# Mixer schedule: new positions for the x-row transposes, the within-chunk products, the second silu and the FFN input transposes

A Trainium2 kernel in raw Bass, reviewed for correctness before it was run.

## The reference

~~~python
import numpy as np
import jax
import jax.numpy as jnp
def _softmax(x, axis=-1):
    return jax.nn.softmax(x, axis=axis)
def _gelu(x):
    return jax.nn.gelu(x, approximate=True)
def _silu(x):
    return jax.nn.silu(x)
def _sigmoid(x):
    return jax.nn.sigmoid(x)
def _layernorm(x, axis=-1, eps=1e-05):
    m = jnp.mean(x, axis=axis, keepdims=True)
    v = jnp.var(x, axis=axis, keepdims=True)
    return (x - m) / jnp.sqrt(v + eps)
def _scatter_add(tgt, idx, src, axis=0):
    return tgt.at[idx].add(src)
def _segment_sum(src, seg, n):
    return jax.ops.segment_sum(src, seg, n)
kernel_name = 'mk_macaron_d1_jaxref_r4_623bad'
def setup_inputs(seed: int=0):
    np.random.seed(seed)
    _w = jnp.asarray
    def _L0_attn_setup():
        import jax, jax.numpy as jnp
        import numpy as np
        from jax import lax
        HIDDEN = 512
        INTER = 1024
        NHEADS = 64
        HEADDIM = INTER // NHEADS
        STATE = 128
        NGROUPS = 1
        CONVK = 4
        CHUNK = 64
        CONV_DIM = INTER + 2 * NGROUPS * STATE
        EPS = 1e-05
        DT_MIN, DT_MAX = (0.0, 100.0)
        def _segsum(x):
            l = x.shape[-1]
            xx = jnp.broadcast_to(x[..., None], x.shape + (l,))
            m1 = jnp.tril(jnp.ones((l, l), bool), -1)
            s = jnp.cumsum(jnp.where(m1, xx, 0.0), axis=-2)
            m2 = jnp.tril(jnp.ones((l, l), bool), 0)
            return jnp.where(m2, s, -jnp.inf)
        key = jax.random.key(seed)
        ks = jax.random.split(key, 4)
        B, S = (1, 1024)
        std = 0.02
        return {'hidden_states': jax.random.normal(ks[0], (B, S, HIDDEN), jnp.float32), 'in_proj_w': jax.random.normal(ks[1], (INTER + CONV_DIM + NHEADS, HIDDEN), jnp.float32) * std, 'conv_w': jax.random.normal(ks[2], (CONV_DIM, 1, CONVK), jnp.float32) * std, 'conv_b': jnp.zeros((CONV_DIM,), jnp.float32), 'dt_bias': jnp.ones((NHEADS,), jnp.float32), 'A_log': jnp.log(jnp.arange(1, NHEADS + 1, dtype=jnp.float32)), 'D': jnp.ones((NHEADS,), jnp.float32), 'norm_w': jnp.ones((INTER,), jnp.float32), 'out_proj_w': jax.random.normal(ks[3], (HIDDEN, INTER), jnp.float32) * std}
    _L0_attn_in = _L0_attn_setup()
    def _L0_ffn_setup():
        import jax, jax.numpy as jnp
        import numpy as np
        HIDDEN = 512
        INTER = 2048
        SCALE = 64.0
        def fwht(x):
            orig_shape = x.shape
            n = orig_shape[-1]
            x = x.reshape(-1, n)
            h = 1
            while h < n:
                x = x.reshape(-1, n // (2 * h), 2, h)
                a, b = (x[:, :, 0, :], x[:, :, 1, :])
                x = jnp.stack([a + b, a - b], axis=2).reshape(-1, n)
                h *= 2
            return (x / jnp.sqrt(jnp.asarray(n, x.dtype))).reshape(orig_shape)
        key = jax.random.key(seed)
        ks = jax.random.split(key, 8)
        inp = jax.random.normal(ks[0], (4, 512, HIDDEN), dtype=jnp.float32)
        SU_ug = jnp.where(jax.random.bernoulli(ks[1], 0.5, (HIDDEN,)), 1.0, -1.0).astype(jnp.float32)
        SU_dp = jnp.where(jax.random.bernoulli(ks[2], 0.5, (INTER,)), 1.0, -1.0).astype(jnp.float32)
        Wscale_ug = jax.random.uniform(ks[3], (2 * INTER,), jnp.float32, 0.5, 1.5)
        Wscale_dp = jax.random.uniform(ks[4], (HIDDEN,), jnp.float32, 0.5, 1.5)
        W_up = jax.random.normal(ks[5], (INTER, HIDDEN), dtype=jnp.float32) * 0.02
        W_gate = jax.random.normal(ks[6], (INTER, HIDDEN), dtype=jnp.float32) * 0.02
        W_down = jax.random.normal(ks[7], (HIDDEN, INTER), dtype=jnp.float32) * 0.02
        return {'input': inp, 'SU_ug': SU_ug, 'SU_dp': SU_dp, 'Wscale_ug': Wscale_ug, 'Wscale_dp': Wscale_dp, 'W_up': W_up, 'W_gate': W_gate, 'W_down': W_down}
    _L0_ffn_in = _L0_ffn_setup()
    _d = {'L0_attn_hidden_states': _L0_attn_in['hidden_states'], 'L0_attn_in_proj_w': _L0_attn_in['in_proj_w'], 'L0_attn_conv_w': _L0_attn_in['conv_w'], 'L0_attn_conv_b': _L0_attn_in['conv_b'], 'L0_attn_dt_bias': _L0_attn_in['dt_bias'], 'L0_attn_A_log': _L0_attn_in['A_log'], 'L0_attn_D': _L0_attn_in['D'], 'L0_attn_norm_w': _L0_attn_in['norm_w'], 'L0_attn_out_proj_w': _L0_attn_in['out_proj_w'], 'L0_ffn_SU_ug': _L0_ffn_in['SU_ug'], 'L0_ffn_SU_dp': _L0_ffn_in['SU_dp'], 'L0_ffn_Wscale_ug': _L0_ffn_in['Wscale_ug'], 'L0_ffn_Wscale_dp': _L0_ffn_in['Wscale_dp'], 'L0_ffn_W_up': _L0_ffn_in['W_up'], 'L0_ffn_W_gate': _L0_ffn_in['W_gate'], 'L0_ffn_W_down': _L0_ffn_in['W_down']}
    _x0 = _d['L0_attn_hidden_states']
    _d['L0_attn_hidden_states'] = jax.random.normal(jax.random.fold_in(jax.random.key(seed), 1), (4, 512, 512), dtype=_x0.dtype)
    del _x0
    return _d
def reference(L0_attn_hidden_states, L0_attn_in_proj_w, L0_attn_conv_w, L0_attn_conv_b, L0_attn_dt_bias, L0_attn_A_log, L0_attn_D, L0_attn_norm_w, L0_attn_out_proj_w, L0_ffn_SU_ug, L0_ffn_SU_dp, L0_ffn_Wscale_ug, L0_ffn_Wscale_dp, L0_ffn_W_up, L0_ffn_W_gate, L0_ffn_W_down):
    def _L0_attn_ref(hidden_states, in_proj_w, conv_w, conv_b, dt_bias, A_log, D, norm_w, out_proj_w):
        import jax, jax.numpy as jnp
        import numpy as np
        from jax import lax
        HIDDEN = 512
        INTER = 1024
        NHEADS = 64
        HEADDIM = INTER // NHEADS
        STATE = 128
        NGROUPS = 1
        CONVK = 4
        CHUNK = 64
        CONV_DIM = INTER + 2 * NGROUPS * STATE
        EPS = 1e-05
        DT_MIN, DT_MAX = (0.0, 100.0)
        def _segsum(x):
            l = x.shape[-1]
            xx = jnp.broadcast_to(x[..., None], x.shape + (l,))
            m1 = jnp.tril(jnp.ones((l, l), bool), -1)
            s = jnp.cumsum(jnp.where(m1, xx, 0.0), axis=-2)
            m2 = jnp.tril(jnp.ones((l, l), bool), 0)
            return jnp.where(m2, s, -jnp.inf)
        Bsz, S, _ = hidden_states.shape
        proj = hidden_states @ in_proj_w.T
        gate, xBC, dt = jnp.split(proj, [INTER, INTER + CONV_DIM], axis=-1)
        xBC_t = xBC.transpose(0, 2, 1)
        xBC_t = lax.conv_general_dilated(xBC_t, conv_w, (1,), [(CONVK - 1, 0)], dimension_numbers=('NCH', 'OIH', 'NCH'), feature_group_count=CONV_DIM)
        xBC = jax.nn.silu((xBC_t + conv_b[None, :, None]).transpose(0, 2, 1))
        x, Bmat, Cmat = jnp.split(xBC, [INTER, INTER + NGROUPS * STATE], axis=-1)
        A = -jnp.exp(A_log.astype(jnp.float32))
        dt = jnp.clip(jax.nn.softplus(dt + dt_bias), DT_MIN, DT_MAX)
        x = x.reshape(Bsz, S, NHEADS, HEADDIM).astype(jnp.float32)
        Bmat = jnp.tile(Bmat.reshape(Bsz, S, NGROUPS, STATE).astype(jnp.float32), (1, 1, NHEADS // NGROUPS, 1))
        Cmat = jnp.tile(Cmat.reshape(Bsz, S, NGROUPS, STATE).astype(jnp.float32), (1, 1, NHEADS // NGROUPS, 1))
        pad = (CHUNK - S % CHUNK) % CHUNK
        D_res = D[..., None] * jnp.pad(x, ((0, 0), (0, pad), (0, 0), (0, 0)))
        x = x * dt[..., None]
        Adt = A * dt
        def chunk(t):
            t = jnp.pad(t, ((0, 0), (0, pad)) + ((0, 0),) * (t.ndim - 2))
            return t.reshape(t.shape[0], -1, CHUNK, *t.shape[2:])
        x_c, A_c, B_c, C_c = (chunk(x), chunk(Adt), chunk(Bmat), chunk(Cmat))
        A_c = A_c.transpose(0, 3, 1, 2)
        A_cum = jnp.cumsum(A_c, axis=-1)
        L = jnp.exp(_segsum(A_c))
        G = jnp.einsum('bclhn,bcshn->bclsh', C_c, B_c)
        M = G * L.transpose(0, 2, 3, 4, 1)
        Y_diag = jnp.einsum('bclsh,bcshp->bclhp', M, x_c)
        decay_states = jnp.exp(A_cum[..., -1:] - A_cum)
        B_decay = B_c * decay_states.transpose(0, 2, 3, 1)[..., None]
        states = jnp.einsum('bclhn,bclhp->bchpn', B_decay, x_c)
        states = jnp.concatenate([jnp.zeros_like(states[:, :1]), states], axis=1)
        decay_chunk = jnp.exp(_segsum(jnp.pad(A_cum[..., -1], ((0, 0), (0, 0), (1, 0)))))
        new_states = jnp.einsum('bhzj,bjhpn->bzhpn', decay_chunk, states)
        states = new_states[:, :-1]
        state_decay_out = jnp.exp(A_cum).transpose(0, 2, 3, 1)
        Y_off = jnp.einsum('bclhn,bchpn->bclhp', C_c, states) * state_decay_out[..., None]
        y = (Y_diag + Y_off).reshape(Bsz, -1, NHEADS, HEADDIM) + D_res
        y = y[:, :S].reshape(Bsz, S, INTER)
        y = y * jax.nn.silu(gate)
        var = jnp.mean(jnp.square(y), axis=-1, keepdims=True)
        y = y * lax.rsqrt(var + EPS) * norm_w
        return y @ out_proj_w.T
    def _L0_ffn_ref(input, SU_ug, SU_dp, Wscale_ug, Wscale_dp, W_up, W_gate, W_down):
        import jax, jax.numpy as jnp
        import numpy as np
        HIDDEN = 512
        INTER = 2048
        SCALE = 64.0
        def fwht(x):
            orig_shape = x.shape
            n = orig_shape[-1]
            x = x.reshape(-1, n)
            h = 1
            while h < n:
                x = x.reshape(-1, n // (2 * h), 2, h)
                a, b = (x[:, :, 0, :], x[:, :, 1, :])
                x = jnp.stack([a + b, a - b], axis=2).reshape(-1, n)
                h *= 2
            return (x / jnp.sqrt(jnp.asarray(n, x.dtype))).reshape(orig_shape)
        n = SU_ug.shape[0]
        x = input.reshape(-1, n)
        x = fwht(x * SU_ug) / SCALE
        x_up = x @ W_up.T * (Wscale_ug[:INTER] * SCALE)
        x_gate = x @ W_gate.T * (Wscale_ug[INTER:] * SCALE)
        x = jax.nn.silu(x_gate) * x_up
        x = fwht(x * SU_dp) / SCALE
        x = x @ W_down.T * (Wscale_dp * SCALE)
        return x.reshape(input.shape)
    x = L0_attn_hidden_states
    x = x + 0.5 * _L0_ffn_ref(_layernorm(x, axis=-1), L0_ffn_SU_ug, L0_ffn_SU_dp, L0_ffn_Wscale_ug, L0_ffn_Wscale_dp, L0_ffn_W_up, L0_ffn_W_gate, L0_ffn_W_down)
    x = x + _L0_attn_ref(_layernorm(x, axis=-1), L0_attn_in_proj_w, L0_attn_conv_w, L0_attn_conv_b, L0_attn_dt_bias, L0_attn_A_log, L0_attn_D, L0_attn_norm_w, L0_attn_out_proj_w)
    x = x + 0.5 * _L0_ffn_ref(_layernorm(x, axis=-1), L0_ffn_SU_ug, L0_ffn_SU_dp, L0_ffn_Wscale_ug, L0_ffn_Wscale_dp, L0_ffn_W_up, L0_ffn_W_gate, L0_ffn_W_down)
    return x
_drawn_inputs = setup_inputs
def setup_inputs(seed=0):
    import zlib
    import numpy as np
    out = dict(_drawn_inputs(seed))
    spreads = {'L0_attn_conv_b': (0.0, 0.1),
     'L0_attn_dt_bias': (1.0, 0.2),
     'L0_attn_D': (1.0, 0.2),
     'L0_attn_norm_w': (1.0, 0.2)}
    factors = {}
    for name, (base, spread) in spreads.items():
        noise = np.random.default_rng([zlib.crc32(name.encode()), seed]).standard_normal(out[name].shape)
        drawn = base * np.exp(spread * noise) if base else spread * noise
        out[name] = jnp.asarray(drawn.astype(out[name].dtype))
    for name, factor in factors.items():
        out[name] = (out[name] * factor).astype(out[name].dtype)
    return out
~~~

## The kernel before

This version passed the check below.

Parts that the change does not touch are left out, as marked.

~~~python
from contextlib import ExitStack
import math
import numpy as np
import concourse.bass as bass
from concourse import mybir
F32 = mybir.dt.float32
F32R = mybir.dt.float32r
ALU = mybir.AluOpType
ACT = mybir.ActivationFunctionType
P = 128
BATCH, SEQ, HID = 4, 512, 512
TOK = BATCH * SEQ
NT = TOK // P
KH = HID // P
FF = 2048
CH = 256
NC = FF // CH
FB = FF // P
TPG = 512 // P
INTER, STATE, HEADS, HDIM = 1024, 128, 64, 16
NB = INTER // P
HPB = P // HDIM
NIN = 2 * NB + 3
BI_B, BI_C, BI_DT = 2 * NB, 2 * NB + 1, 2 * NB + 2
NCK = SEQ // P
EPS = 1e-5
C_H, C_I4, C_I2, C_END = 0, P, 2 * P, 2 * P + HEADS
_c = np.cumsum([0, KH, FB, 1, 1, NB, 40, 10, NB, HID]).tolist()
P_SUG, P_SUD, P_ALOG, P_DTB, P_D, P_CW, P_CB, P_NW, P_WDP, P_END = _c
PASSES = ((0, 0), (0, 1), (1, 0))
# ... lines 31 to 48 left out
def program(nc, x, wug, wsc, wdn, win, wout, cst, par, out):
    ug_s = nc.dram_tensor("ug_split", [NC, P, 2 * KH * 2 * CH], F32, kind="Internal").ap()
    dn_s = nc.dram_tensor("dn_split", [NC, P, 2 * 2 * HID], F32, kind="Internal").ap()
    in_s = nc.dram_tensor("in_split", [NIN + 1, P, 2 * HID], F32, kind="Internal").ap()
    out_s = nc.dram_tensor("out_split", [NB, P, 2 * HID], F32, kind="Internal").ap()
    mid_s = nc.dram_tensor("down_half", [FB, P, HID], F32, kind="Internal").ap()
    cum_m = nc.dram_tensor("cum_move", [NB, 2 * HPB, SEQ], F32, kind="Internal").ap()
    cum_s = nc.dram_tensor("cum_stay", [2, SEQ // 64, HEADS, 64], F32, kind="Internal").ap()
    with ExitStack() as ctx:
        res = ctx.enter_context(nc.sbuf_tensor("res", [P, NT, HID], F32))
        cs = ctx.enter_context(nc.sbuf_tensor("cs", [P, C_END], F32))
        pr = ctx.enter_context(nc.sbuf_tensor("pr", [P, P_WDP], F32))
        sug = ctx.enter_context(nc.sbuf_tensor("sug", [P, KH], F32))
        sud = ctx.enter_context(nc.sbuf_tensor("sud", [P, FB], F32))
        acol = ctx.enter_context(nc.sbuf_tensor("acol", [P, 1], F32))
        i2r = ctx.enter_context(nc.sbuf_tensor("i2r", [P, HEADS], F32R))
        ones = ctx.enter_context(nc.sbuf_tensor("ones", [P, P], F32))
        xn = ctx.enter_context(nc.sbuf_tensor("xn", [P, TPG, HID], F32))
        with nc.sbuf_tensor("raw", [P, 2, KH, 2 * CH], F32) as raw:
            pass
        fxT = ctx.enter_context(nc.sbuf_tensor("fxT", [P, 2, KH, SEQ], F32R))
        with nc.sbuf_tensor("draw", [P, 2, 2, HID], F32) as draw:
            pass
        wi = [ctx.enter_context(nc.sbuf_tensor(f"wi{i}", [P, 2, KH, P], F32R)) for i in range(2)]
        with nc.sbuf_tensor("last", [P, 2, HID], F32) as last:
            pass
        with nc.sbuf_tensor("parts", [P, 3, 2, HID], F32R) as parts:
            pass
        wj = [ctx.enter_context(nc.sbuf_tensor(f"wj{i}", [P, 2, KH, P], F32R)) for i in range(3)]
        xT = ctx.enter_context(nc.sbuf_tensor("xT", [P, 2, KH, SEQ], F32R))
        sc = ctx.enter_context(nc.sbuf_tensor("sc", [P, NC, 4], F32))
        gate = ctx.enter_context(nc.semaphore("gate"))
        projected = ctx.enter_context(nc.semaphore("projected"))
        wi_full = [ctx.enter_context(nc.semaphore(f"wi_full{i}")) for i in range(2)]
        wj_full = [ctx.enter_context(nc.semaphore(f"wj_full{i}")) for i in range(3)]
        banks = [ctx.enter_context(nc.psum_tensor(f"bank{i}", [P, 512], F32)) for i in range(8)]
# ... lines 85 to 121 left out
def begin(nc, s, x, wug, wsc, wdn, win, wout, cst, par, ug_s, dn_s, in_s, out_s, mid_s):
# ... lines 123 to 125 left out
    UNITS = 2 * NC
    PQ = P // FB
# ... lines 128 to 143 left out
    with ExitStack() as ctx:
        def sb(name, shape, dt=F32):
            return ctx.enter_context(nc.sbuf_tensor(f"b_{name}", shape, dt))
        def sem(name):
            return ctx.enter_context(nc.semaphore(f"b_{name}"))
# ... lines 149 to 168 left out
        U, D, T = banks[0:4], banks[4:8], banks[6:8]
        H, I = cs[:, C_H:C_H + P], cs[:, C_I4:C_I4 + P]
# ... lines 171 to 180 left out
        def copies(i):
            return len([n for n in range(i) if not by_vector(n)])
        def scaled_before(i):
            return len([n for n in range(i) if by_vector(n)])
# ... lines 185 to 207 left out
        def low_done(eng, m):
            if 0 <= m <= NIN:
                eng.wait_ge(s_mlo, m + 1)
            elif m > NIN:
                eng.wait_ge(s_mlv, m - NIN)
        block = ctx.enter_context(nc.Block())
        @block.sync
        def _(sp):
            def fetch(c):
                if c >= 4:
                    sp.wait_ge(s_pl, halves["ug", c - 2, KH - 1][0] + 1)
                elif c >= 2:
                    sp.wait_ge(s_tm, turns["ug", c - 2, KH - 1] + 1)
                sp.dma_start(raw[:, c % 2].rearrange("p k n -> p (k n)"), wug[c]).then_inc(s_fr[c % 2], 16)
            def fetch_down(c):
                if c >= 3:
                    sp.wait_ge(s_pl, halves["dn", c - 2, 1][0] + 1)
                elif c >= 2:
                    sp.wait_ge(s_tm, turns["dn", c - 2, 1] + 1)
                sp.dma_start(draw[:, c % 2], mid_s[2 * c:2 * c + 2].rearrange("a p n -> p a n")).then_inc(s_dr[c % 2], 16)
# ... lines 228 to 270 left out
            for i in range(FB):
                if i < 4:
                    sp.wait_ge(s_gp, i + 1)
                elif by_vector(i):
                    sp.wait_ge(s_gv, scaled_before(i) + 1)
                else:
# ... lines 277 to 314 left out
        def _(pool):
            def butterflies(c, second):
                r = raw[:, c % 2]
                if not second:
                    pool.wait_ge(s_fr[c % 2], 16 * (c // 2 + 1))
                    wait(pool, s_fb, 4 * (c - 1))
# ... lines 321 to 355 left out
        def _(pe):
# ... lines 357 to 366 left out
            def turn(key, after=0):
# ... lines 368 to 371 left out
                if key[:2] == ("x", 3):
                    pe.wait_ge(*((s_sil, 2 * UNITS - 1 + k) if k < 2 else (s_h, 2 * UNITS - 3 + k)))
                elif i >= 10:
                    pe.wait_ge(s_tl, i - 1)
                elif i >= 8:
                    group_free(FB - 10 + i)
                elif i >= 4:
                    pe.wait_ge(s_tl, i - 3)
                to = turn_bank(key)
                if kind == "x":
                    pe.wait_ge(s_row, TPG * c + k + 1)
                    for n in range(KH):
                        ins = pe.transpose(to[:, ck(n)], xn[:, k, ck(n)], I)
                elif key in halves:
                    n, slot, _ = halves[key]
                    pe.wait_ge(s_pl, n + 1)
                    for h in range(2):
                        ins = pe.matmul(to[:], Hr[:], parts[:, slot, h, :], start=(h == 0), stop=(h == 1))
                elif kind == "ug":
                    pe.wait_ge(*((s_fb, 4 * c) if c else (s_b0, 4)))
                    ins = pe.matmul(to[:], H, raw[:, c % 2, k, :], start=True, stop=True)
# ... lines 393 to 472 left out
        def _(act):
# ... lines 474 to 476 left out
            def turn(key):
# ... lines 478 to 480 left out
                if kind == "x":
                    ins = act.copy(turned[c][:, 0, :, ck(k)], frm.rearrange("p (k n) -> p k n", k=KH))
                elif kind == "ug":
                    if k == 0:
                        wait(act, s_us, 16 * (c - 1))
# ... lines 486 to 491 left out
            def rows(c, ts=range(TPG)):
# ... lines 493 to 495 left out
                for t in ts:
                    at = TPG * (0, 1, 1, 0)[c] + t
                    act.activation(xn[:, t, :], res[:, TPG * (0, 1, 2, 0)[c] + t, :], ACT.Identity,
                                   bias=mv[:, 1, at:at + 1], scale=mv[:, 3, at:at + 1]).then_inc(s_row, 1)
            def silu(n, j):
                act.wait_ge(s_u, 4 * n + j + 1)
                wait(act, s_h, 2 * n - 1 + j)
# ... lines 503 to 546 left out
            for n in range(UNITS - 1):
                keys = unit_turns(n)
                silu(n, 0)
                if n == 0:
                    group(11)
                    group(13)
                for key in keys[0]:
                    turn(key)
                silu(n, 1)
                if n == 0:
                    group(15)
# ... lines 558 to 569 left out
                high_blocks(n)
            silu(UNITS - 1, 0)
            silu(UNITS - 1, 1)
            high_blocks(UNITS - 1)
            rows(3, (0, 1))
# ... lines 575 to 580 left out
        def _(dve):
# ... lines 582 to 589 left out
            def turn(key):
# ... lines 591 to 593 left out
                if kind == "x":
                    ins = dve.tensor_tensor(turned[c][:, 1, :, ck(k)], frm.rearrange("p (k n) -> p k n", k=KH),
                                            turned[c][:, 0, :, ck(k)].bitcast(F32), ALU.subtract)
                elif kind == "ug":
                    to = wu[c % 2]
                    ins = dve.scalar_tensor_tensor(to[:, 1, k, :], frm, sug[:, k:k + 1], to[:, 0, k, :].bitcast(F32),
# ... lines 600 to 724 left out
def mixer(nc, s, ug_s, dn_s, wsc, in_s, out_s, cum_m, cum_s, out):
# ... lines 726 to 728 left out
    LCONV = 2 + NB
    LGATE = 1 + NB
    QL = 64
    NK = SEQ // QL
    NS = NK - 1
    NPC = SEQ // P
    QUADS = HPB // 2
    ROWS = 2 * HPB + 2 * NK
    NEVER = float(2 ** 80)
    HALF = P // 2
    NPAIR = NB // 2
    ITEMS = BATCH + 2
    order = [BI_DT, BI_B, BI_C] + [i for b in range(NB) for i in (NB + b, b)]
    with ExitStack() as ctx:
        def sb(name, shape, dt=F32):
            return ctx.enter_context(nc.sbuf_tensor(f"m_{name}", shape, dt))
        def sem(name):
            return ctx.enter_context(nc.semaphore(f"ms_{name}"))
# ... lines 747 to 760 left out
        L = sb("L", [P, 2, 4, SEQ])
# ... lines 762 to 779 left out
        PB, A, Y, X, S, F = banks[0], banks[1], banks[2], banks[3], banks[4:6], banks[6:8]
        O = S[0]
        I = cs[:, C_I4:C_I4 + P]
# ... lines 783 to 827 left out
        def _(sp):
# ... lines 829 to 876 left out
            for q in range(ITEMS):
                mix, more, other = q < BATCH, q < BATCH - 1, q < ITEMS - 1
                m0 = NIN * q + 3
                for b in range(NB):
                    at, end = NC * q + b, b == NB - 1
                    if not mix:
                        if 4 * at + 5 < 4 * NC * ITEMS:
                            load_up(4 * at + 5)
# ... lines 885 to 890 left out
                    if b:
                        load_down(at)
                    if mix and (b < NB - 2 or more):
                        load_in(m0 + 2 * (b + 2) if not end else m0 + 2 * NB + 2)
                    if at:
                        load_up(4 * at + 4)
                    load_up(4 * at + 5)
                    if mix and not end:
                        heads(q, b + 1)
                    if mix and (b < NB - 2 or more):
                        load_in(m0 + 2 * (b + 2) + 1 if not end else m0 + 2 * NB + 3)
                    load_up(4 * at + 6)
                    if 0 <= last_pair(q, b) < NPAIR * BATCH - 1:
                        load_out(last_pair(q, b) + 1)
                    if not end:
                        load_up(4 * at + 7)
                if q == BATCH - 1:
# ... lines 908 to 926 left out
        def _(pe):
            def in_proj(q, n, half=None):
# ... lines 929 to 936 left out
                if q == 0 and n < 4:
                    pass
                elif n == 0:
                    pe.wait_ge(s_pev, LGATE * q)
                elif n == 1 or q == 0 and n == 4:
                    pe.wait_ge(s_pev, LGATE * q + 1)
                elif n < 5:
                    pe.wait_ge(s_cv, LCONV * q + n - 1)
                elif n % 2:
                    pe.wait_ge(s_pev, LGATE * q + (n - 1) // 2)
                else:
# ... lines 948 to 957 left out
            def turn_tile(q, i):
# ... lines 959 to 965 left out
                ins.then_inc(s_tr, 1)
            def beside_turn(i, t):
                mixed = min(i, BATCH)
                pe.wait_ge(s_fxn, before_item(i) + t + 1)
                if i == ITEMS - 1:
                    pe.wait_ge(s_v, BATCH)
                elif t == 0:
                    pe.wait_ge(s_z, NB * mixed)
                elif t == 1:
                    pe.wait_ge(s_st, NB * mixed)
                elif t == 2:
                    pe.wait_ge(s_L, QUADS * NB * mixed)
                else:
# ... lines 979 to 996 left out
            def gate0(at, pairs):
                if pairs:
                    pe.wait_ge(s_oa, TPG * pairs - 1)
                elif opens(at):
                    wait(pe, s_acc, TPG * at)
                else:
# ... lines 1003 to 1007 left out
            def gate1(at):
                if not opens(at):
                    pe.wait_ge(s_acc, TPG * at)
                pe.wait_ge(s_sil, 2 * at + 1)
# ... lines 1012 to 1015 left out
            def down(at, t, pairs=0):
                if t == 0:
# ... lines 1018 to 1021 left out
                    wait(pe, s_oa, TPG * pairs)
                elif t == 1:
                    pe.wait_ge(s_sil, 2 * at + 2 if closes(at) else 2 * at + 3)
                else:
# ... lines 1026 to 1040 left out
            def out_proj(pair, at):
                pe.wait_ge(s_wo, 32 * (pair + 1))
                pe.wait_ge(s_yl, 2 * (pair + 1))
                for t in range(TPG):
                    if t >= 2:
                        pe.wait_ge(s_oa, TPG * pair + t - 1)
                    elif t == 0:
                        pe.wait_ge(s_sil, 2 * at + 2)
                    else:
# ... lines 1050 to 1061 left out
            def decay(q, b, j):
# ... lines 1063 to 1066 left out
                pe.matmul(A[:], stn[:, j, :], mvg[:], start=True, stop=True).then_inc(s_A, 1)
            def x_rows(q, b):
                pe.wait_ge(s_xcv, LCONV * q + 2 + b + 1)
                if b == 0:
# ... lines 1071 to 1075 left out
                ins.then_inc(s_X, 1)
            def ydiag(q, b):
                wait(pe, s_y, NB * q + b)
                pe.wait_ge(s_dd, q + 1)
# ... lines 1080 to 1091 left out
                    wait(pe, s_fxlo, TPG * q)
                else:
                    pe.wait_ge(s_z, NB * q + b)
                    if b == 1:
                        wait(pe, s_v, q)
                for k in range(NS):
                    i, at = k // 2, half(k % 2)
                    ins = pe.matmul(S[k % 2][:, ck(i)], Bt[at, i, :], xd[at, i, :], start=True, stop=True)
                ins.then_inc(s_S, 1)
            def times_start(q, b):
                pe.wait_ge(s_ix, NB * q + b + 1)
                pe.wait_ge(s_xd, NB * q + b + 1)
                pe.matmul(X[:], i2x[:, b % 2, :], aS[:], start=True, stop=True).then_inc(s_E, 1)
            def from_states(q, b):
                pe.wait_ge(s_st, NB * q + b + 1)
                for k in range(1, NK):
                    ins = pe.matmul(O[:, cq(k)], sta[:, k - 1, :], Cf[:, cq(k)], start=True, stop=True)
                ins.then_inc(s_O, 1)
            def products(q):
                pe.wait_ge(s_xcv, LCONV * q + 2)
                wait(pe, s_fxlo, TPG * q)
                for k in range(NK):
                    for e in range(2):
                        ins = pe.matmul(X[half(e), cq(k)], Bf[:, cq(k)], Cf[:, cq(k)], start=True, stop=True)
                ins.then_inc(s_G, 1)
            def turn_b(q):
                pe.wait_ge(s_xcv, LCONV * q + 1)
                wait(pe, s_fxlo, TPG * (q - 1) + 3)
                for i in range(NPC):
                    ins = pe.transpose(S[0][:, ck(i)], Bf[:, ck(i)], I)
                ins.then_inc(s_B, 1)
            def ends_out(q):
                pe.wait_ge(s_dg, q + 1)
                wait(pe, s_fxlo, TPG * (q - 1) + 3)
                wait(pe, s_L, QUADS * NB * q)
                pe.matmul(A[:, 0:(NS - 1) * HEADS], ones[0:HEADS, :], dg[:].rearrange("p k h -> p (k h)"),
                          start=True, stop=True).then_inc(s_dgx, 1)
            def turn_d(q):
                pe.wait_ge(s_w, q + 1)
                wait(pe, s_y, NB * q)
                for i, rows in enumerate((dtf, de)):
                    for k in range(NPC):
                        at = HEADS * (NPC * i + k)
                        ins = pe.transpose(Y[:, at:at + HEADS], rows[0:HEADS, ck(k)], cs[0:HEADS, C_I4:C_I4 + HEADS])
                ins.then_inc(s_D, 1)
            in_proj(0, 1)
            up0(0)
            in_proj(0, 2)
            gate1(0)
            in_proj(0, 3)
            in_proj(0, 4, 0)
            ends_out(0)
            in_proj(0, 4, 1)
            turn_b(0)
            up1(0)
            products(0)
            turn_d(0)
            pe.wait_ge(s_c0, 3)
            pe.wait_ge(s_z0, 4)
            for q in range(BATCH):
                more = q < BATCH - 1
                for b in range(NB):
                    at = NC * q + b
                    end = b == NB - 1
                    pair = last_pair(q, b)
                    x_rows(q, b)
                    decay(q, b, 0)
                    if at == 0:
                        in_proj(q, 5, 0)
                        decay(q, b, 1)
                        in_proj(q, 5, 1)
                        decay(q, b, 2)
                        new_states(q, b)
                        decay(q, b, 3)
                    elif b == 0:
                        in_proj(q, 5, 0)
                        decay(q, b, 1)
                        in_proj(q, 5, 1)
                        decay(q, b, 2)
                        new_states(q, b)
                        decay(q, b, 3)
                        up0(at)
                    else:
                        down(at - 1, 0, last_pair(q, b - 1) + 1)
                        if end:
                            turn_tile(q + 1, 0)
                        down(at - 1, 1)
                        decay(q, b, 1)
                        down(at - 1, 2)
                        if end:
                            turn_tile(q + 1, 1)
                        decay(q, b, 2)
                        down(at - 1, 3)
                        if end:
                            turn_tile(q + 1, 2)
                        decay(q, b, 3)
                        if b == 1 and q:
                            sums(q - 1)
                        if not end:
                            in_proj(q, 5 + 2 * b)
                    if b:
                        new_states(q, b)
                    if end:
                        turn_tile(q + 1, 3)
                    times_start(q, b)
                    if b:
                        up0(at)
                    if end and more:
                        in_proj(q + 1, 0)
                    if at:
                        gate1(at)
                    if at == 0:
                        gate0(at + 1, 0)
                    ydiag(q, b)
                    from_states(q, b)
                    if not end:
                        in_proj(q, 6 + 2 * b)
                    elif more:
                        in_proj(q + 1, 1)
                    if at:
                        up1(at)
                    if pair >= 0:
                        out_proj(pair, at)
                    if at and (not end or not more):
                        gate0(at + 1, pair + 1)
                if not more:
                    continue
                at = NC * q + NB - 1
                in_proj(q + 1, 2)
                beside_turn(q + 1, 0)
                down(at, 0, NPAIR * (q + 1) - 1)
                beside_turn(q + 1, 1)
                down(at, 1)
                beside_turn(q + 1, 2)
                down(at, 2)
                beside_turn(q + 1, 3)
                down(at, 3)
                in_proj(q + 1, 3)
                products(q + 1)
                turn_b(q + 1)
                gate0(at + 1, 0)
                ends_out(q + 1)
                in_proj(q + 1, 4)
                turn_d(q + 1)
            for at in range(NC * BATCH, NC * ITEMS):
                q, b = at // NC, at % NC
                pair = last_pair(q, b)
                down(at - 1, 0, last_pair(q, b - 1) + 1 if b else NPAIR * BATCH - 1 if q == BATCH else 0)
                down(at - 1, 1)
                if q == BATCH and b == 1:
                    sums(q - 1)
                down(at - 1, 2)
                down(at - 1, 3)
                up0(at)
                gate1(at)
                if q == BATCH and b == 6:
                    for t in range(TPG):
                        beside_turn(q + 1, t)
                up1(at)
                if pair >= 0:
                    out_proj(pair, at)
                if at < NC * ITEMS - 1:
                    gate0(at + 1, pair + 1)
            down_last(NC * ITEMS - 1)
        @block.scalar
        def _(act):
            def raw(q, n, col):
                at = (1, 2)[n] if n < 2 else 3 + 2 * (n - 2)
                act.wait_ge(s_in, NIN * q + at + 1)
                if (q, n) != (0, 2):
                    wait(act, s_xcv, LCONV * q + n)
                w = P_CW + 4 * col
                act.activation(conv_tile(q, n), bank_of(q, at)[:], ACT.Identity, scale=pr[:, w + 3:w + 4],
                               bias=pr[:, P_CB + col:P_CB + col + 1]).then_inc(s_rw, 1)
            def conv_silu(q, n, dst):
                act.wait_ge(s_cv, LCONV * q + n + 1)
                act.activation(dst, conv_tile(q, n), ACT.Silu).then_inc(s_xcv, 1)
            def b_silu(q):
                wait(act, s_mv, NB * q)
                wait(act, s_mp, NB * q)
                conv_silu(q, 0, Bf[:])
            def c_silu(q):
                wait(act, s_O, NB * q)
                conv_silu(q, 1, Cf[:])
            def x_silu(q, b):
                wait(act, s_X, NB * q + b - 1)
                wait(act, s_y, NB * q + b - 1)
                conv_silu(q, 2 + b, xc[:, b % 2, :])
            def gate(q, b):
                act.wait_ge(s_in, NIN * q + 5 + 2 * b)
                wait(act, s_yf, NB * q + b - 1)
                act.activation(zs[:, b % 2, :], PB[:], ACT.Silu).then_inc(s_pev, 1)
            def turn_tile(q, i):
                act.wait_ge(s_tr, TPG * (q - 1) + i + 1)
                act.wait_ge(s_in, NIN * q)
                act.copy(xT[:, 0, :, ck(i)], PB[:].rearrange("p (k n) -> p k n", k=KH)).then_inc(s_xhi, 1)
            def beside_turn(i, t):
                act.wait_ge(s_ftr, before_item(i) + t + 1)
                act.wait_ge(s_u, 2 * NC * min(i, BATCH))
                act.copy(fxT[:, 0, :, ck(t)], beside_bank(i, t)[:].rearrange("p (k n) -> p k n", k=KH)).then_inc(s_fxhi, 1)
            def silu(at, j):
                act.wait_ge(s_g, 2 * at + j + 1)
                wait(act, s_lo, 2 * at - 1 + j)
# ... lines 1295 to 1341 left out
                else:
                    act.wait_ge(s_tr, TPG * (q - 1) + i - 1)
                act.activation(xn[:, i % 2, :], tiles(q)[i], ACT.Identity, bias=mv[:, 0, 1, i:i + 1],
                               scale=mv[:, 0, 3, i:i + 1]).then_inc(s_xn, 1)
            def beside_row(i, t):
                act.wait_ge(s_fs, min(i, BATCH))
                if i == ITEMS - 1:
                    act.wait_ge(s_Y, NB * BATCH)
                elif t < 2:
                    act.wait_ge(s_tr, TPG * i)
                else:
                    act.wait_ge(s_ftr, before_item(i) + t - 1)
                act.activation(beside_tile(i, t), tiles(i + BATCH)[t], ACT.Identity, bias=mv[:, 1, 1, t:t + 1],
                               scale=mv[:, 1, 3, t:t + 1]).then_inc(s_fxn, 1)
            def sums_high(q):
                act.wait_ge(s_cu, q + 1)
                wait(act, s_E, NB * q)
                act.activation(aS[:], du[:], ACT.Copy, scale=acol[:, 0:1]).then_inc(s_ah, 1)
            def to_end(q):
                act.wait_ge(s_ce, q + 1)
                act.activation(de[0:HEADS, :], de[0:HEADS, :], ACT.Exp, scale=acol[0:HEADS, 0:1]).then_inc(s_xe, 1)
            def b_rows(q):
                act.wait_ge(s_B, q + 1)
                wait(act, s_S, NB * q)
                act.copy(Bt[:].rearrange("p c n -> p (c n)"), S[0][:]).then_inc(s_bt, 1)
            def end_decays(q):
                act.wait_ge(s_dgx, q + 1)
                wait(act, s_st, NB * q)
                act.activation(dc[:], A[:, 0:(NS - 1) * HEADS], ACT.Exp).then_inc(s_dc, 1)
            silu(0, 0)
            step_in(0)
            step_exp(0)
            raw(0, 0, NB)
            step_ln(0)
            step_inverse(0)
            b_silu(0)
            raw(0, 1, NB + 1)
            silu(0, 1)
            sums_high(0)
            raw(0, 2, 0)
            to_end(0)
            end_decays(0)
            c_silu(0)
            b_rows(0)
            gate(0, 0)
            x_silu(0, 0)
            hidden_high(0, 0)
            hidden_high(0, 1)
            for q in range(BATCH):
                more = q < BATCH - 1
                for b in range(NB):
                    at = NC * q + b
                    end = b == NB - 1
                    older = (q, b - 1) if b else (q - 1, NB - 1) if q else None
                    for j in range(QUADS):
                        decay_exp(q, b, j)
                        if end:
                            turn_tile(q + 1, j)
                            if j < 2:
                                row(q + 1, j + 2)
                    if older:
                        high(*older)
                    if not end:
                        raw(q, 3 + b, b + 1)
                    times(q, b)
                    if at:
                        hidden_high(at, 0)
                    if end and more:
                        step_in(q + 1)
                    if older:
                        square(*older)
                    if end and more:
                        step_exp(q + 1)
                        raw(q + 1, 0, NB)
                    if at:
                        silu(at, 1)
                    if not end:
                        x_silu(q, b + 1)
                        gate(q, b + 1)
                    elif more:
                        b_silu(q + 1)
                    if at:
                        hidden_high(at, 1)
                    if not end or not more:
                        silu(at + 1, 0)
                    if b == NB - 2:
                        row(q + 1, 0)
                        row(q + 1, 1)
                if not more:
                    continue
                beside_row(q + 1, 0)
                beside_row(q + 1, 1)
                step_ln(q + 1)
                step_inverse(q + 1)
                raw(q + 1, 1, NB + 1)
                beside_turn(q + 1, 0)
                beside_row(q + 1, 2)
                beside_turn(q + 1, 1)
                beside_row(q + 1, 3)
                c_silu(q + 1)
                beside_turn(q + 1, 2)
                beside_turn(q + 1, 3)
                sums_high(q + 1)
                to_end(q + 1)
                raw(q + 1, 2, 0)
                b_rows(q + 1)
                end_decays(q + 1)
                x_silu(q + 1, 0)
                silu(NC * (q + 1), 0)
                gate(q + 1, 0)
            for at in range(NC * BATCH, NC * ITEMS):
                q, b = at // NC, at % NC
                if at == NC * BATCH:
                    high(q - 1, NB - 1)
                hidden_high(at, 0)
                if at == NC * BATCH:
                    square(q - 1, NB - 1)
                silu(at, 1)
                hidden_high(at, 1)
                if at < NC * ITEMS - 1:
                    silu(at + 1, 0)
                if q == BATCH and b == 5:
                    for t in range(TPG):
                        beside_row(q + 1, t)
                if q == BATCH and b == 6:
                    for t in range(TPG):
                        beside_turn(q + 1, t)
        @block.vector
        def _(dve):
            own = Chain(dve, s_own)
            def stats(q, slot):
                return normalize(dve, st[:, slot], mv[:, slot], None, tiles(q), own, None)
            def bias(slot, done):
                dve.scalar_tensor_tensor(mv[:, slot, 1, :], mv[:, slot, 0, :], -1.0, mv[:, slot, 3, :],
                                         ALU.mult, ALU.mult).then_inc(done, 1)
            def turn_tile(q, i):
                dve.wait_ge(s_xhi, TPG * (q - 1) + i + 1)
                dve.tensor_tensor(xT[:, 1, :, ck(i)], PB[:].rearrange("p (k n) -> p k n", k=KH),
                                  xT[:, 0, :, ck(i)].bitcast(F32), ALU.subtract).then_inc(s_xlo, 1)
            def beside_turn(i, t):
                dve.wait_ge(s_fxhi, before_item(i) + t + 1)
                to = fxT
                dve.tensor_tensor(to[:, 1, :, ck(t)], beside_bank(i, t)[:].rearrange("p (k n) -> p k n", k=KH),
# ... lines 1485 to 1641 left out
            for q in range(BATCH):
# ... lines 1643 to 1645 left out
                for b in range(NB):
                    at = NC * q + b
                    end = b == NB - 1
                    pair = last_pair(q, b)
                    scaled(q, b)
                    if b:
                        add_down(at - 1, 0)
                    if end:
                        turn_tile(q + 1, 0)
                    scaled_end(q, b)
# ... lines 1656 to 1658 left out
                    if at == 0:
                        hidden_low(at, 0)
                    if end:
                        turn_tile(q + 1, 1)
                    if b:
                        add_down(at - 1, 2)
                    if not end:
                        times_g(q, b, 1)
                    if at == 0:
                        hidden_low(at, 1)
                    if end:
                        turn_tile(q + 1, 2)
                    if b:
                        add_down(at - 1, 3)
                    times_g(q, b, 2)
                    if b == 1 and q:
                        keep_sums(q - 1)
                    if end:
                        turn_tile(q + 1, 3)
                    if b == 4 and more:
# ... lines 1679 to 1681 left out
                    states(q, b)
                    if not end:
                        conv(q, 3 + b, b + 1)
                    if at:
                        hidden(at, 0)
                        hidden_low(at, 0)
                    if end and more:
                        step_abs(q + 1)
                        step_one(q + 1)
                        step_rest(q + 1)
                    within(q, b)
                    carried(q, b)
                    if end and more:
                        conv(q + 1, 0, NB)
                    if b == 1 and q:
# ... lines 1697 to 1713 left out
                    if pair >= 0:
                        for t in range(1, TPG):
                            add_out(pair, t)
                if not more:
                    continue
                at = NC * q + NB - 1
                step_out(q + 1)
                conv(q + 1, 1, NB + 1)
                add_down(at, 0)
                beside_turn(q + 1, 0)
                add_down(at, 1)
                beside_turn(q + 1, 1)
                add_down(at, 2)
                beside_turn(q + 1, 2)
                run_sums(q + 1)
                beside_turn(q + 1, 3)
                add_down(at, 3)
                sums_low(q + 1)
# ... lines 1732 to 1736 left out
            for at in range(NC * BATCH, NC * ITEMS):
# ... lines 1738 to 1745 left out
                if q == BATCH and b == NB - 1:
                    for t in range(TPG):
                        beside_turn(q + 1, t)
                hidden(at, 0)
                hidden_low(at, 0)
# ... lines 1751 to 1830 left out
def kernel(**inputs):
    import concourse.bacc as _bacc
    from concourse.bass_utils import run_bass_kernel_spmd as _run
    I = {k.split("_", 1)[1]: np.asarray(v) for k, v in inputs.items()}
# ... lines 1835 to 1837 left out
    def rows(wT):
        K, N = wT.shape
# ... lines 1840 to 1853 left out
    cst = np.concatenate([had, np.tile(eye, (1, 4)), np.tile(np.eye(HEADS, dtype=f), (2, 1))], 1)
    par = np.concatenate([
        cols(I["ffn_SU_ug"]), cols(I["ffn_SU_dp"]),
        np.tile(I["attn_A_log"], 2)[:, None], np.tile(I["attn_dt_bias"], 2)[:, None],
# ... lines 1858 to 1863 left out
    args = [nc.dram_tensor(k, v.shape, F32, kind="ExternalInput").ap() for k, v in arrays.items()]
    args.append(nc.dram_tensor("out", (TOK, HID), F32, kind="ExternalOutput").ap())
# ... lines 1866 to 1869 left out
~~~

## The change

The change shortens the wait at the start of each head-block trip of the mixer. ScalarE produces the next block's activated x straight after `times`, next to the second FFN silu, and TensorE transposes it as soon as `from_states` has been issued, so VectorE finds the rows ready when the next trip opens. `ydiag` moves ahead of the FFN's up and gate matmuls in the steady trips. At batch boundaries the transposes that prepare the next FFN input are issued in pairs between the down matmuls.

~~~diff
--- before.py
+++ after.py
@@ -1153,9 +1153,10 @@
                 for b in range(NB):
                     at = NC * q + b
                     end = b == NB - 1
                     pair = last_pair(q, b)
-                    x_rows(q, b)
+                    if b == 0 or at == 1:
+                        x_rows(q, b)
                     decay(q, b, 0)
                     if at == 0:
                         in_proj(q, 5, 0)
                         decay(q, b, 1)
@@ -1193,18 +1194,23 @@
                         new_states(q, b)
                     if end:
                         turn_tile(q + 1, 3)
                     times_start(q, b)
+                    if at and not end:
+                        ydiag(q, b)
                     if b:
                         up0(at)
                     if end and more:
                         in_proj(q + 1, 0)
                     if at:
                         gate1(at)
                     if at == 0:
                         gate0(at + 1, 0)
-                    ydiag(q, b)
+                    if at == 0 or end:
+                        ydiag(q, b)
                     from_states(q, b)
+                    if at and not end:
+                        x_rows(q, b + 1)
                     if not end:
                         in_proj(q, 6 + 2 * b)
                     elif more:
                         in_proj(q + 1, 1)
@@ -1218,14 +1224,14 @@
                     continue
                 at = NC * q + NB - 1
                 in_proj(q + 1, 2)
                 beside_turn(q + 1, 0)
+                beside_turn(q + 1, 1)
                 down(at, 0, NPAIR * (q + 1) - 1)
-                beside_turn(q + 1, 1)
                 down(at, 1)
                 beside_turn(q + 1, 2)
+                beside_turn(q + 1, 3)
                 down(at, 2)
-                beside_turn(q + 1, 3)
                 down(at, 3)
                 in_proj(q + 1, 3)
                 products(q + 1)
                 turn_b(q + 1)
@@ -1403,8 +1409,11 @@
                         high(*older)
                     if not end:
                         raw(q, 3 + b, b + 1)
                     times(q, b)
+                    if at and not end:
+                        silu(at, 1)
+                        x_silu(q, b + 1)
                     if at:
                         hidden_high(at, 0)
                     if end and more:
                         step_in(q + 1)
@@ -1412,12 +1421,13 @@
                         square(*older)
                     if end and more:
                         step_exp(q + 1)
                         raw(q + 1, 0, NB)
-                    if at:
+                    if at == 0:
+                        x_silu(q, b + 1)
+                    elif end:
                         silu(at, 1)
                     if not end:
-                        x_silu(q, b + 1)
                         gate(q, b + 1)
                     elif more:
                         b_silu(q + 1)
                     if at:
~~~

## The check

The check is the build for the chip, then a run in the instruction-level simulator with its race detector on. The run must end, and the outputs must be finite and agree with the reference within bounds. The ways it can end:

A. it passes
B. a data race: two accesses to the same memory (SBUF, PSUM or DRAM) that nothing orders, a PSUM bank conflict among them
C. a semaphore race: a wait that different increments can meet, or an increment or clear that is not ordered with a wait and can change what the wait sees
D. deadlock or hang: instructions wait on each other for ever, whether the build finds the cycle, the simulator stops, or the run times out
E. NaN or inf turns up in an output or on the way
F. wrong values: finite, but they differ from the reference by more than the check allows
G. a read of memory that was never written or still holds another tile's data, or an access out of bounds
H. the build refuses the kernel: no space, an operand or instruction that the hardware rules do not allow, or a check of the builder such as low-precision accumulation
I. the chip stops the program with an error

## The review, before the run

**Coverage of the moved calls.**
- `x_rows`: trips 0 and 1 issue their own at the top. Trips with `at and not end` issue (q, b+1), and b = 0 always issues at the top. For q = 0 that gives b = 0, 1, then 2..7 from trips 1..6. For q ≥ 1 it gives 0, then 1..7 from trips 0..6. Each block appears once and in order, so `s_X` counts hold.
- `ydiag`: `at and not end` and `at == 0 or end` are complements.
- `x_silu` and `silu(at, 1)`: at 0 issues only `x_silu(0, 1)`. Middle trips issue both, and end trips issue only `silu`. `s_xcv` and `s_sil` keep their order.

**Bank X.** It carries `x_rows(q,b)`, then `times_start(q,b)`, then `x_rows(q,b+1)`.
- `times_start` still waits `s_xd >= NB*q+b+1`, so the row read is over.
- The early `x_rows(q,b+1)` waits `s_xcv >= LCONV*q+2+(b+1)+1`. ScalarE raises that after `times(q,b)` in its own order, as before.

**Buffer `xc`.** `x_silu(q,b+1)` overwrites the slot of block b-1. Its waits become `s_X >= NB*q+b` and `s_y >= NB*q+b`, both about block b-1. They are explicit and unaffected by position. At b = 0 they read NB*q, the last block of the previous batch.

**Deadlock, steady trip.**
- `x_rows(q,b+1)` needs `x_silu(q,b+1)`, which needs `conv(q,3+b)` on VectorE and, ahead of it on ScalarE, `silu(at,1)`.
- `conv` follows `states(q,b)`, which needs `new_states(q,b)`, earlier on TensorE. Its raw input comes from `in_proj(q,5+2b)`, also earlier.
- `silu(at,1)` needs `gate1(at)`, which stays ahead of `x_rows`, and `s_lo >= 2*at`, raised in trip at-1.
- `hidden_high(at,0)` and `square` now follow `x_silu`. `conv` precedes `hidden(at,0)` and `hidden_low(at,0)` on VectorE, so neither `silu` nor `x_silu` needs them.
- `ydiag` before `up0` needs this trip's decay products and `s_y` of b-1. The visible VectorE calls before `states` need `down(at-1,*)`, `decay` and `new_states`, all earlier on TensorE, and never `up0(at)` or `gate1(at)`.
- SP queue: the loads for `up0`, `gate1` and `up1` of this trip were queued in the previous trip. Only `load_in(8+2b)` and later entries can depend on matmuls now behind `x_rows`, and `x_rows` needs none of them.

**Orderings that were only implied.**
- `s_X(q,b+1)` no longer implies that `square(q,b-1)` is done. VectorE's next `times_g` consumes next-trip `decay_exp` results, which follow all of ScalarE's trip b. `hidden(at+1,0)`, which consumes `silu(at+1,0)`, also precedes `within(q,b+1)`. A y buffer overwritten there stays ordered.
- `gate1(at)` and `from_states(q,b)` still precede the new `x_rows` on TensorE.
- `states(q,b+1)` against `from_states(q,b)`: `x_rows` is placed after `from_states`.

**Boundary transposes.**
- Turn 1 needs `beside_row` 1, which waits only for `s_fs` and `s_tr`.
- Turn 2 needs row 2, freed by turn 0. Turn 3 needs row 3, freed by turn 1. None needs `down(at,2)`.
- VectorE takes `add_down(at,0)`, turn 0, `add_down(at,1)`, turn 1. TensorE has issued all four producers before turns 2 and 3.
- The visible bank waits (`s_z`, `s_st`, `s_L`) concern the finished batch. `products`, `turn_b` and `ends_out` keep their `s_fxlo` waits.

**Numerics.** Operands, shapes and accumulation groups are unchanged.

**Least trusted place.** The omitted waits of `x_rows`, `ydiag` and the t = 3 arm of `beside_turn`. If that arm needed VectorE's turn 2, it would wait behind `add_down(at,2)`, whose `down(at,2)` is now later. `products` waits for all four `s_fxlo` counts before writing X, which suggests turn 3 has X to itself.

Chances: A 87%, B 4%, C 1%, D 5%, E 0.5%, F 1%, G 0.5%, H 0.5%, I 0.5%.

Forecast: A

## The result

The version passed the check. It also gave the right result on a Trainium2 chip.

## An earlier try

An earlier version of this change deadlocked:

~~~text
DeadlockException: Deadlock detected!
simulate(): machine quiescent with 10 timeline(s) still parked — deadlock:
  core 0 I-13276: parked on SemWait { wait: SyncWait { sync_type: semaphore, id: 101, ant_name: Some("projected"), wait_mode: sem_ge_imm, wait_value: Some(19), wait_reg: None }, receive_overhead_ns: 4 }
  core 0 I-15408: parked on SemWait { wait: SyncWait { sync_type: semaphore, id: 231, ant_name: Some("ms_fu"), wait_mode: sem_ge_imm, wait_value: Some(14), wait_reg: None }, receive_overhead_ns: 7 }
  core 0 I-15410: parked on DeviceAcquire { device: Engine { engine: DVE, component: WAIT_STAGE }, role: OTHER, parts: DeviceParts { mask: 65535, mode: 0 } }
  core 0 I-15412: parked on DeviceAcquire { device: Engine { engine: DVE, component: WAIT_STAGE }, role: OTHER, parts: DeviceParts { mask: 65535, mode: 0 } }
  core 0 I-18398: parked on SemWait { wait: SyncWait { sync_type: semaphore, id: 195, ant_name: Some("ms_L"), wait_mode: sem_ge_imm, wait_value: Some(30), wait_reg: None }, receive_overhead_ns: 35 }
  core 0 I-18400: parked on DeviceAcquire { device: Engine { engine: Pool, component: WAIT_STAGE }, role: OTHER, parts: DeviceParts { mask: 65535, mode: 0 } }
[cut]
~~~

From that version to this one:

~~~diff
--- before.py
+++ after.py
@@ -1148,19 +1148,19 @@
             turn_d(0)
             pe.wait_ge(s_c0, 3)
             pe.wait_ge(s_z0, 4)
             for q in range(BATCH):
                 more = q < BATCH - 1
                 for b in range(NB):
                     at = NC * q + b
                     end = b == NB - 1
                     pair = last_pair(q, b)
-                    if b == 0:
+                    if b == 0 or at == 1:
                         x_rows(q, b)
                     decay(q, b, 0)
                     if at == 0:
                         in_proj(q, 5, 0)
                         decay(q, b, 1)
                         in_proj(q, 5, 1)
                         decay(q, b, 2)
                         new_states(q, b)
                         decay(q, b, 3)
@@ -1168,18 +1168,20 @@
                         in_proj(q, 5, 0)
                         decay(q, b, 1)
                         in_proj(q, 5, 1)
                         decay(q, b, 2)
                         new_states(q, b)
                         decay(q, b, 3)
                         up0(at)
                     else:
                         down(at - 1, 0, last_pair(q, b - 1) + 1)
+                        if end:
+                            turn_tile(q + 1, 0)
                         down(at - 1, 1)
                         decay(q, b, 1)
                         down(at - 1, 2)
                         if end:
                             turn_tile(q + 1, 1)
                         decay(q, b, 2)
                         down(at - 1, 3)
                         if end:
                             turn_tile(q + 1, 2)
@@ -1187,34 +1189,33 @@
                         if b == 1 and q:
                             sums(q - 1)
                         if not end:
                             in_proj(q, 5 + 2 * b)
                     if b:
                         new_states(q, b)
                     if end:
                         turn_tile(q + 1, 3)
                     times_start(q, b)
-                    if at:
+                    if at and not end:
                         ydiag(q, b)
                     if b:
                         up0(at)
                     if end and more:
                         in_proj(q + 1, 0)
                     if at:
                         gate1(at)
                     if at == 0:
                         gate0(at + 1, 0)
+                    if at == 0 or end:
                         ydiag(q, b)
                     from_states(q, b)
-                    if not end:
+                    if at and not end:
                         x_rows(q, b + 1)
-                    if b == NB - 2:
-                        turn_tile(q + 1, 0)
                     if not end:
                         in_proj(q, 6 + 2 * b)
                     elif more:
                         in_proj(q + 1, 1)
                     if at:
                         up1(at)
                     if pair >= 0:
                         out_proj(pair, at)
                     if at and (not end or not more):
@@ -1403,31 +1404,35 @@
                         if end:
                             turn_tile(q + 1, j)
                             if j < 2:
                                 row(q + 1, j + 2)
                     if older:
                         high(*older)
                     if not end:
                         raw(q, 3 + b, b + 1)
                     times(q, b)
+                    if at and not end:
+                        silu(at, 1)
+                        x_silu(q, b + 1)
                     if at:
                         hidden_high(at, 0)
                     if end and more:
                         step_in(q + 1)
                     if older:
                         square(*older)
                     if end and more:
                         step_exp(q + 1)
                         raw(q + 1, 0, NB)
-                    if at:
+                    if at == 0:
+                        x_silu(q, b + 1)
+                    elif end:
                         silu(at, 1)
                     if not end:
-                        x_silu(q, b + 1)
                         gate(q, b + 1)
                     elif more:
                         b_silu(q + 1)
                     if at:
                         hidden_high(at, 1)
                     if not end or not more:
                         silu(at + 1, 0)
                     if b == NB - 2:
                         row(q + 1, 0)
~~~

## Which parts matter

Each of these was run through the same check:

- the change without its part at lines 1157 to 1157 (from `x_rows(q, b)`) of the kernel before: failed with a data race ("PsumBankConflict: PSUM bank conflict (core 0): DVE READ(bank3) and the earlier PE WRITE(bank3) both use PSUM bank 3, partitions 0-31, and nothing orders them: the earlier instruction is PE instruction #1705 and engine DVE is only synchronized with PE instructions through #1689. Two engines may not access one 2048-byte PSUM bank within the same 32-partition quadrant at the same time, reads included and whether or not their bytes overlap (here partitions 0-127 on PE and 0-63 on DVE): the bank is one single-ported RAM per partition and the hardware does not")
- the change without its part at lines 1197 to 1197 (from `if b:`) of the kernel before: deadlocked ("DeadlockException: Deadlock detected! / simulate(): machine quiescent with 6 timeline(s) still parked — deadlock: /   core 0 I-12088: parked on SemWait { wait: SyncWait { sync_type: semaphore, id: 233, ant_name: Some("ms_fh"), wait_mode: sem_ge_imm, wait_value: Some(4), wait_reg: None }, receive_overhead_ns: 4 }")
- the change without its part at lines 1205 to 1207 (from `ydiag(q, b)`) of the kernel before: failed with a data race ("PsumBankConflict: PSUM bank conflict (core 0): DVE READ(bank2) and the earlier PE WRITE(bank2) both use PSUM bank 2, partitions 0-31, and nothing orders them: the earlier instruction is PE instruction #1683 and engine DVE is only synchronized with PE instructions through #1654. Two engines may not access one 2048-byte PSUM bank within the same 32-partition quadrant at the same time, reads included and whether or not their bytes overlap (here partitions 0-31 on PE and 0-127 on DVE): the bank is one single-ported RAM per partition and the hardware does not")

## Why

**Each moved call is still issued exactly once, and the three left-out runs, which break this, all fail.** Counts on banks X and Y depend on this.

- `x_rows`: `if b == 0 or at == 1:` at the top of a trip and `if at and not end:` with `x_rows(q, b + 1)` after `from_states` do not overlap. With the top call left unconditional, block (0, 2) is the first issued twice by the code. The run failed on bank 3, which is `X`: the DVE read was ordered after PE instructions through #1689, and the PE write #1705 was unordered with it.
- `ydiag`: `if at and not end:` and `if at == 0 or end:` are complements. Without the early call, trips 1 to 6 of batch 0 never issue it, and the run deadlocked. The printed waiter wants `ms_fh` at 4. That fits VectorE held in block 1, if the semaphore counts two per FFN unit.
- With lines 1205 to 1207 left as before, `ydiag` runs twice from trip 1 and the early `x_rows` is missing. The run failed first on bank 2, which is `Y`, and this fits the doubled `ydiag`.

**Bank X is handed over by waits inside the called functions.** `times_start` waits `pe.wait_ge(s_xd, NB * q + b + 1)`, which is taken to be raised after the rows are used (that line is left out). The early `x_rows(q, b + 1)` waits `s_xcv`, which `x_silu(q, b + 1)` raises after `times(q, b)` on ScalarE. As far as the printed waits show, putting that `x_silu` above `times` would lose the second order (not run).

**The early `x_rows` can be met.** Ahead of its `x_silu` on ScalarE stands `silu(at, 1)`, which waits `s_g` at `2 * at + 2`. `gate1(at)` precedes `x_rows` on TensorE. The convolution that feeds it follows `states(q, b)`, whose `new_states` is also earlier on TensorE. Moving `gate1` below `x_rows` would close a cycle (not run).

**The earlier try shows how such a cycle forms.** There `turn_tile(q + 1, 0)` stood in trip `b == NB - 2`.

- On TensorE, trip 6 of batch 0 had, in this order, `from_states`, `x_rows`, `turn_tile(1, 0)`, `in_proj(0, 18)`, `up1(6)`.
- On ScalarE, the same trip runs `gate(0, 7)`, then `hidden_high(6, 1)`, then `silu(7, 0)`, then `row(1, 0)`.
- `gate(0, 7)` waits `s_in` at `5 + 2 * 7 = 19`, reached by `in_proj(0, 18)`. That call stands behind `turn_tile(1, 0)`, which needs the row that ScalarE issues after `gate`.

The dump has `projected` at 19 and `ms_fu` at 14, the count that `up1(6)` would bring at two per unit. Both fit. `ms_L` at 30 is also beyond the 28 that trips 0 to 6 give. The semaphore names and the row wait in TensorE's `turn_tile` are inferred, because those lines are left out. The present version issues that tile in the end trip, after the rows, as the kernel before did.

**The boundary transposes.** `beside_turn` 0 and 1 now precede `down(at, 0)`, and 2 and 3 precede `down(at, 2)`. VectorE still takes `add_down(at, 0)` first, and TensorE reaches `down(at, 0)` without needing it. The passing run crossed three such boundaries.

**Not settled.** No run leaves out the boundary change or the ScalarE change alone. The earlier try differs in several places, so its failure does not show that the others were needed. No speed is shown.

## On a chip

This version also gave the right result on a Trainium2 chip, so the question is narrowed to other timings and to speed, on which no chip run is printed. The Trainium skill's "PSUM — Partial Sum Buffer" says colliding reads can return wrong data near the edge of the overlap window even without an error. One right result therefore supports the semaphore order on banks X and Y but does not replace it.

## The review in hindsight

The review was right, and its first section holds the two facts that the left-out runs test. It wrote that "each block appears once and in order, so `s_X` counts hold" and that the two `ydiag` conditions "are complements". The three left-out runs break exactly these two facts, and each fails.

Its liveness argument for `x_rows` also went to the right kind of danger: what stands ahead of `x_silu` on ScalarE and ahead of `x_rows` on TensorE. By the reading above, the earlier try deadlocked through a call placed ahead of `in_proj` and `up1` in the same stretch of the trip, so giving D the largest share among the failures was sensible.

The least trusted place, the omitted waits of `x_rows`, `ydiag` and the t = 3 arm of `beside_turn`, held in the passing run. The support given for the t = 3 arm was thin: "which suggests turn 3 has X to itself" reads a bank assignment off another function's wait, and the arm itself is left out. The review marked it as unproven, so this is a limit and not a wrong step.

## What to carry to other kernels

When a call moves to another place in a trip under a condition, list the trips covered by the old and new places and check that every index is issued exactly once. In the runs here a doubled issue became a PSUM bank conflict and a missing one a deadlock. When a waiting call is hoisted on an in-order engine, list what now stands behind it, and check that its producer on the other engine does not come after a wait for one of those calls.
